# A change to a kernel

A Trainium2 kernel in raw Bass for eight cores. Each change is traced through the code before it is run; then its result is given, and at the end why.

## The inputs

From the reference program:

~~~python
kernel_name = 'mk_decoder_preln_d2_seqx_r2_6e9c13'
~~~

The reference program's inputs, by name, type and shape, before any split over the cores:

~~~text
x: float32 [8, 100, 512]
ctx_768: float32 [8, 722, 384]
L0_attn_time_decay: float32 [512]
L0_attn_time_first: float32 [512]
L0_attn_w_tk: float32 [512, 512]
L0_attn_w_tv: float32 [512, 512]
L0_attn_w_tr: float32 [512, 512]
L0_attn_w_ck: float32 [512, 2048]
L0_attn_w_cv: float32 [2048, 512]
L0_attn_w_cr: float32 [512, 512]
L0_attn_ln1_g: float32 [512]
L0_attn_ln1_b: float32 [512]
L0_attn_ln2_g: float32 [512]
L0_attn_ln2_b: float32 [512]
L0_attn_mix_k: float32 [1, 1, 512]
L0_attn_mix_v: float32 [1, 1, 512]
L0_attn_mix_r: float32 [1, 1, 512]
L0_attn_cmix_k: float32 [1, 1, 512]
L0_attn_cmix_r: float32 [1, 1, 512]
L0_xattn_Wq: float32 [512, 512]
L0_xattn_bq: float32 [512]
L0_xattn_Wk: float32 [384, 512]
L0_xattn_bk: float32 [512]
L0_xattn_Wv: float32 [384, 512]
L0_xattn_bv: float32 [512]
L0_xattn_Wo: float32 [512, 512]
L0_xattn_bo: float32 [512]
L0_ffn_centroids: float32 [8, 512]
L0_ffn_W1: float32 [8, 512, 2048]
L0_ffn_b1: float32 [8, 2048]
L0_ffn_W2: float32 [8, 2048, 512]
L0_ffn_b2: float32 [8, 512]
L1_attn_weight_q: float32 [512, 512]
L1_attn_weight_k: float32 [512, 512]
L1_attn_weight_v: float32 [512, 512]
L1_attn_theta: float32 [512]
L1_xattn_Wq: float32 [512, 1024]
L1_xattn_Wk: float32 [384, 1024]
L1_xattn_Wv: float32 [384, 1024]
L1_xattn_Wo: float32 [1024, 512]
L1_xattn_bo: float32 [512]
L1_ffn_qweights: int32 [6, 512, 512]
L1_ffn_scales: float32 [6, 512, 32]
L1_ffn_biases: float32 [6, 512]
L1_ffn_lora_a: float32 [6, 32, 512]
L1_ffn_lora_b: float32 [6, 512, 32]
L1_ffn_ln_gamma: float32 [3, 512]
L1_ffn_ln_beta: float32 [3, 512]
~~~

## The kernel

This version passes the check below. Parts that the changes do not touch are left out, as marked.

~~~python
from contextlib import ExitStack
import concourse.bass as bass
from concourse import mybir
from concourse.alu_op_type import AluOpType as ALU
F32, F32R, I32 = mybir.dt.float32, mybir.dt.float32r, mybir.dt.int32
ACT = mybir.ActivationFunctionType
AX = mybir.AxisListType
CORES = 8
P = 128
B, S, C = 8, 100, 512
KC = C // P
NKV, CKV = 722, 384
KX = CKV // P
KH = NKV // 2
KPARTS = (slice(0, KH + KH % 2), slice(KH + KH % 2, NKV))
KVC = -(-NKV // P)
KVR = NKV - (KVC - 1) * P
H = 16
FF = 4 * C
E = 8
NJ = FF // C
LAYERS = 6
GROUP, RANK = 16, 32
EPS, NEG_INF, CLAMP = 1e-5, -1e38, 1e4
RING = 7
PAIRS = 3
PROBS = 4
# ... lines 28 to 56 left out
class Steps:
    def __init__(self, eng, sem):
        self.eng, self.sem, self.n = eng, sem, 0
# ... lines 60 to 62 left out
    def settle(self):
        self.eng.wait_ge(self.sem, self.n)
class Core:
    def __init__(self, nc, ctx, d):
        self.nc, self.d, self.ctx = nc, d, ctx
        self.sems = {}
        self.ps = ctx.enter_context(nc.psum_tensor("ps", [P, 8, 512], F32))
# ... lines 70 to 79 left out
        self.ident = sb("ident", [P, P])
# ... lines 81 to 83 left out
        self.nmax = sb("nmax", [S, PROBS, 1])
        self.bound = sb("bound", [S, PROBS, 1])
        self.low_clamp = sb("low_clamp", [S, 1])
        self.rec = sb("rec", [S, H])
        self.rec_t = sb("rec_t", [H, S])
# ... lines 89 to 98 left out
    def shared(self, *all_wanted):
        sets = []
        for wanted in all_wanted:
            with ExitStack() as st:
                sets.append([st.enter_context(self.nc.sbuf_tensor(n, shape, dt)) for n, shape, dt in wanted])
        size = max(sum(-(-4 * np_prod(s[1:]) // 64) * 64 for _, s, _ in wanted) for wanted in all_wanted)
        self.sb(all_wanted[0][0][0] + "_space", [P, size // 4])
        return sets
    def sem(self, name):
        if name not in self.sems:
            self.sems[name] = self.ctx.enter_context(self.nc.semaphore(name))
        return self.sems[name]
    def col(self, name, i=0, n=1):
        return self.par[:, COL[name] + i:COL[name] + i + n]
    def slot(self, b):
        return self.ring[:, b % RING]
    def wait_block(self, eng, b):
        eng.wait_ge(self.load[b % RING], self.loads[b])
    def load_block(self, sp, b):
# ... lines 118 to 120 left out
        sem, d = self.load[b % RING], self.d
        if kind == "w":
            sp.dma_start(self.slot(b), d["w"][d["w_at"][what]].rearrange("p (k n) -> p k n", n=C)).then_inc(sem, 16)
        elif kind == "kv":
            sp.dma_start(self.slot(b)[:, 0:KX], d["kv"][d["kv_at"][what]].rearrange("p (k n) -> p k n", n=C)).then_inc(sem, 16)
        elif kind == "q":
            sp.dma_start(self.slot(b).bitcast(I32), d["qw"][what].rearrange("p (k n) -> p k n", n=C)).then_inc(sem, 16)
        else:
            n = P // GROUP
            for k in range(KC):
                part = d["scales"][what, n * k:n * k + n, :].unsqueeze(1).to_broadcast([n, GROUP, C])
                sp.dma_start(self.slot(b)[:, k], part).then_inc(sem, 16)
def spread(cols, n=S):
    return cols.unsqueeze(2).to_broadcast([cols.shape[0], cols.shape[1], n])
def norm(m, dve, own, src, dst, eps=EPS):
# ... lines 136 to 140 left out
    dve.tensor_scalar(m.mv[:, 1:2], m.mv[:, 1:2], eps, None, ALU.add).then_inc(m.sem("norm_var"), 1)
# ... lines 142 to 146 left out
def keep_warm(m, pe, bank, n):
    for _ in range(n):
        pe.matmul(m.ps[:, bank, 0:P], m.ident[:, :], m.ident[:, :], start=True, stop=True)
def to_channels(m, pe, src, bank, chunks=KC):
    for k in range(chunks):
        last = pe.transpose(m.ps[:, bank, k * S:(k + 1) * S], src[:, k * P:(k + 1) * P], m.ident[0:S, 0:S])
# ... lines 153 to 155 left out
def linear_channels(m, pe, b, src, bank):
    m.wait_block(pe, b)
    for c in range(KC):
        for k in range(KC):
            last = pe.matmul(m.ps[:, bank, c * S:(c + 1) * S], m.slot(b)[:, k, c * P:(c + 1) * P], src[:, k, :],
                             start=k == 0, stop=k == KC - 1)
    return last
def linear_tokens(m, pe, b, src, bank, start=True, stop=True):
    m.wait_block(pe, b)
    for k in range(KC):
        last = pe.matmul(m.ps[0:S, bank, :], src[:, k, :], m.slot(b)[:, k, :], start=start and k == 0, stop=stop and k == KC - 1)
    return last
class TimeMix:
# ... lines 169 to 187 left out
    def tensor_back(self, pe):
        m = self.m
        pe.wait_ge(m.sem("tm_ry"), 1)
        for k in range(KC):
            last = pe.transpose(m.ps[0:S, 3, k * P:(k + 1) * P], self.a[:, 0, k, :], m.ident[:, :])
        last.then_inc(m.sem("tm_back"), 1)
    def gpsimd(self, pool):
        m = self.m
        pool.wait_ge(m.sem("tm_h"), 1)
        for i in range(3):
            pool.tensor_tensor(self.b[:, i], self.h[:, :, 0:S], spread(self.keep[:, i]), ALU.mult).then_inc(m.sem("tm_old"), 1)
    def scalar(self, act, beside):
# ... lines 200 to 202 left out
        act.activation(self.t[:, :, :, :], self.t[:, :, :, :], ACT.Exp).then_inc(m.sem("wkv_exp"), 1)
        act.wait_ge(m.sem("tm_mm"), 2)
        act.activation(self.v[:, :, :], turned(m, 1), ACT.Copy).then_inc(m.sem("tm_v"), 1)
# ... lines 206 to 210 left out
        act.activation(self.t[:, :, :, :], self.t[:, :, :, :], ACT.Exp).then_inc(m.sem("wkv_exp"), 1)
        act.wait_ge(m.sem("tm_mm"), 3)
        act.activation(self.r[:, :, :], turned(m, 2), ACT.Exp, scale=-1.0).then_inc(m.sem("tm_v"), 1)
        beside(3)
        act.wait_ge(m.sem("wkv_diff"), 4)
        act.activation(self.f[:, :, :, :], self.f[:, :, :, :], ACT.Exp).then_inc(m.sem("wkv_exp"), 1)
        beside(4)
    def vector(self, dve, own):
# ... lines 219 to 239 left out
        for i, n in enumerate(("mix_k", "mix_v", "mix_r")):
# ... lines 241 to 243 left out
            dve.tensor_tensor(self.a[:, i], self.a[:, i], self.b[:, i], ALU.add).then_inc(m.sem("tm_mixed"), 1)
# ... lines 245 to 298 left out
        dve.tensor_tensor(self.a[:, 0], f[:, 0], top[:, :, :], ALU.mult).then_inc(m.sem("tm_ry"), 1)
# ... lines 300 to 302 left out
class WideMLP:
    A_BANK, T_BANK, Y_BANK = 0, 2, 4
# ... lines 305 to 315 left out
    def sem(self, n):
        return self.m.sem(f"{self.name}_{n}")
# ... lines 318 to 322 left out
    def high(self, act, i, part=slice(0, KC)):
# ... lines 324 to 331 left out
    def low(self, eng, i):
        m = self.m
        eng.wait_ge(self.sem(f"w_high{i % PAIRS}"), i // PAIRS + 1)
        eng.tensor_tensor(self.pairs[:, i % PAIRS, 1], m.slot(self.raw[i]), self.pairs[:, i % PAIRS, 0].bitcast(F32),
                          ALU.subtract).then_inc(self.sem(f"w_low{i % PAIRS}"), 1)
    def product(self, pe, bank, src, i, start, stop):
        pe.wait_ge(self.sem(f"w_low{i % PAIRS}"), i // PAIRS + 1)
        w = self.pairs[:, i % PAIRS]
        for k in range(KC):
            for a, b in ((0, 0), (1, 0), (0, 1)):
                last = pe.matmul(self.m.ps[0:S, bank, :], src[:, a, k, :], w[:, b, k, :], start=start and k == 0 and a == b,
                                 stop=stop and k == KC - 1 and b == 1)
        return last
    def tensor(self, pe, beside):
        m, n = self.m, self.n
        for s in range(-2, n):
            if s + 2 < n:
                t = s + 2
                if t >= 2:
                    pe.wait_ge(self.sem("evac"), t - 1)
                self.product(pe, self.A_BANK + t % 2, m.xp, self.index[0, t], True, True).then_inc(self.sem("a_mm"), 1)
            for t in (s + 1, s + 2) if s == n - 3 and not self.relu else (s + 1,) if 0 <= s + 1 < n - 1 + self.relu else ():
                pe.wait_ge(self.sem("evac"), t + 1)
                if t >= 2:
                    pe.wait_ge(self.sem("hb"), t - 1)
                to_channels(m, pe, self.hs[:, t % 2], self.T_BANK + t % 2).then_inc(self.sem("turn"), 1)
# ... lines 358 to 365 left out
    def scalar(self, act, between=None):
# ... lines 367 to 369 left out
        def evac(t):
            act.wait_ge(self.sem("a_mm"), t + 1)
            if t >= 2:
                act.wait_ge(self.sem("turn"), t - 1)
            act.activation(self.hs[:, t % 2], m.ps[0:S, self.A_BANK + t % 2, :], ACT.Relu if self.relu else ACT.Copy).then_inc(self.sem("evac"), 1)
        def activate(t):
            if t >= 2:
                act.wait_ge(self.sem("h_low"), t - 1)
            if self.relu:
                act.wait_ge(self.sem("turn"), t + 1)
                act.activation(self.hb[:, t % 2], turned(m, self.T_BANK + t % 2), ACT.Square).then_inc(self.sem("hb"), 1)
# ... lines 381 to 383 left out
            if t in self.fast:
# ... lines 385 to 387 left out
                act.activation(self.hp[:, t % 2, 0], self.hidden(t), ACT.Copy).then_inc(self.sem("h_high"), 1)
# ... lines 389 to 404 left out
    def vector(self, dve, finish, beside):
# ... lines 406 to 408 left out
        def bias(t):
            dve.wait_ge(self.sem("turn"), t + 1)
            if t >= 2:
                dve.wait_ge(self.sem("hg"), t - 1)
            dve.tensor_tensor(self.hb[:, t % 2], turned(m, self.T_BANK + t % 2), spread(m.col("b1", t * KC, KC)),
                              ALU.add).then_inc(self.sem("hb"), 1)
# ... lines 415 to 456 left out
def split_tokens_scalar(m, act, src, ready, name):
    act.wait_ge(*ready)
    act.activation(m.xp[:, 0], src, ACT.Copy).then_inc(m.sem(f"{name}_x_high"), 1)
# ... lines 460 to 462 left out
class ChannelMix:
# ... lines 464 to 487 left out
    def gpsimd(self, pool):
        m = self.m
        pool.wait_ge(m.sem("cm_h"), 1)
        for i in range(2):
            pool.tensor_tensor(self.b[:, 1 + i], self.h[:, :, 0:S], spread(self.keep[:, i]), ALU.mult).then_inc(m.sem("cm_old"), 1)
        self.mlp.low(pool, PAIRS - 1)
    def scalar(self, act, ahead):
# ... lines 495 to 497 left out
        def gate():
            act.wait_ge(m.sem("cm_cr"), 1)
            act.activation(self.gate, m.ps[0:S, self.GATE_BANK, :], ACT.Exp, scale=-1.0).then_inc(m.sem("cm_exp"), 1)
        self.mlp.scalar(act, gate)
    def vector(self, dve, own):
# ... lines 503 to 516 left out
        for i, n in enumerate(("cmix_k", "cmix_r")):
            own(dve.tensor_tensor(self.a[:, 1 + i], self.h[:, :, 1:], spread(m.col(n, 0, KC)), ALU.mult))
            own.settle()
            dve.wait_ge(m.sem("cm_old"), i + 1)
            dve.tensor_tensor(self.a[:, 1 + i], self.a[:, 1 + i], self.b[:, 1 + i], ALU.add).then_inc(m.sem("cm_mixed"), 1)
        split_tokens_vector(m, dve, self.a[:, 1], "L0")
        def gate(s):
# ... lines 524 to 526 left out
            own(dve.tensor_scalar(self.gate, self.gate, 1.0, None, ALU.add))
            own.settle()
            own(dve.reciprocal(self.gate, self.gate))
            own.settle()
        def finish(e):
            dve.wait_ge(m.sem("L0_b_mm"), NJ)
            own(dve.tensor_tensor(self.t[:, :], m.ps[0:S, WideMLP.Y_BANK, :], self.gate, ALU.mult))
            own.settle()
            own(dve.tensor_tensor(m.x[:, :], m.x[:, :], self.t[:, :], ALU.add))
            own.settle()
        self.mlp.vector(dve, finish, gate)
class KeysValues:
    def __init__(self, m, name, D, wk, wv, kt, vv, bias, banks, high=None):
        self.banks, self.highs = banks, high
        self.m, self.name, self.D, self.kt, self.vv, self.bias = m, name, D, kt, vv, bias
        self.w = wk + wv
        KG = 2 * KC
        self.groups = [("k", i, i, g) for i in range(len(wk)) for g in range(KG)]
        self.keys = len(self.groups)
        self.groups += [("v", i, len(wk) + i, r) for i in range(len(wv)) for r in range(KVC)]
        self.done = [max(g + 1 for g, group in enumerate(self.groups) if group[2] == b) for b in range(len(self.w))]
        for b, block in enumerate(self.w):
            m.free[block] = (m.sem(f"{name}_kv_mm"), self.done[b])
    def last_use(self, bank):
        return max([g + 1 for g in range(len(self.groups)) if self.banks[g % len(self.banks)] == bank], default=1)
    def rows(self, r):
        return P if r < KVC - 1 else KVR
    def high(self, act, b):
# ... lines 555 to 558 left out
        act.activation(self.highs[:, b % 2], m.slot(self.w[b])[:, 0:KX], ACT.Copy).then_inc(m.sem(f"{self.name}_w_high"), 1)
# ... lines 560 to 564 left out
    def tensor(self, pe, lo, hi):
# ... lines 566 to 570 left out
        for g in range(lo, hi):
            what, i, b, j = self.groups[g]
# ... lines 573 to 586 left out
            for k in range(KX):
                for pw, pc in passes:
                    first, final = k == 0 and (pw, pc) == passes[0], k == KX - 1 and (pw, pc) == passes[-1]
                    if what == "k":
                        n, c = divmod(j, KC)
                        part = KPARTS[n]
                        last = pe.matmul(m.ps[:, bank, 0:part.stop - part.start], w[pw][:, k, c * P:(c + 1) * P], ctx[pc][:, k, part],
                                         start=first, stop=final)
                    else:
                        last = pe.matmul(m.ps[0:self.rows(j), bank, :], ctx[pc][:, k, j * P:j * P + self.rows(j)], w[pw][:, k, :],
                                         start=first, stop=final)
            last.then_inc(m.sem(f"{self.name}_kv_mm"), 1)
    def scalar(self, act, lo, hi):
        m = self.m
        for g in range(lo, hi):
            what, i, _, j = self.groups[g]
            act.wait_ge(m.sem(f"{self.name}_kv_mm"), g + 1)
            bank = self.banks[g % len(self.banks)]
            if what == "k":
                n, c = divmod(j, KC)
                part = KPARTS[n]
                to, of = self.kt[:, i * KC + c, part], m.ps[:, bank, 0:part.stop - part.start]
                if self.bias:
                    ins = act.activation(to, of, ACT.Identity, bias=m.col("bk", c))
                else:
                    ins = act.activation(to, of, ACT.Copy)
            else:
                if g == self.keys:
                    act.wait_ge(m.sem(f"{self.name}_pad"), 1)
                hs, n = C // self.D, self.rows(j)
                ins = act.activation(self.vv[0:n, j, i * hs:(i + 1) * hs, :],
                                     m.ps[0:n, bank, :].rearrange("p (h d) -> p h d", d=self.D), ACT.Copy)
            ins.then_inc(m.sem(f"{self.name}_kv"), 1)
    def vector_pad(self, dve):
# ... lines 621 to 627 stand in the diff
    def sem(self, n):
        return self.m.sem(f"{self.name}_{n}")
# ... lines 630 to 761 stand in the diff
            if self.clip:
                own(ins)
                own.settle()
                ins = dve.tensor_tensor(m.ot[:, part], m.ot[:, part], spread(m.col("bv", 0, KC)), ALU.add)
            ins.then_inc(self.sem("ot"), 1)
class CrossAttention:
    def __init__(self, m, name, D, wq, wo, kv, biases, pick):
        self.m, self.name, self.D, self.wq, self.wo, self.biases = m, name, D, wq, wo, biases
        self.core = Attention(m, name, D, kv, biases, pick)
        self.parts = len(wq)
        for i in range(self.parts):
            m.free[wq[i]] = (self.sem("q_mm"), i + 1)
            m.free[wo[i]] = (self.sem("out_mm"), i + 1)
    def sem(self, n):
        return self.m.sem(f"{self.name}_{n}")
    def tensor(self, pe, fill):
        m = self.m
        pe.wait_ge(self.sem("norm"), 1)
        to_channels(m, pe, m.xn, 3).then_inc(self.sem("x_turn"), 1)
        fill(0)
        pe.wait_ge(self.sem("xt"), 1)
        for i, b in enumerate(self.wq):
            pe.wait_ge(self.sem("kv"), self.core.kv.last_use(Attention.O_BANK + i))
            linear_channels(m, pe, b, m.xt, Attention.O_BANK + i).then_inc(self.sem("q_mm"), 1)
        self.core.tensor(pe, lambda: fill(1))
        keep_warm(m, pe, Attention.S_BANK + 2, 6)
        for i, b in enumerate(self.wo):
            pe.wait_ge(self.sem("ot"), i + 1)
            linear_tokens(m, pe, b, m.ot[:, i * KC:(i + 1) * KC], 3, i == 0, i == self.parts - 1).then_inc(self.sem("out_mm"), 1)
    def scalar(self, act, fill, extra):
        m = self.m
        act.wait_ge(self.sem("x_turn"), 1)
        act.activation(m.xt[:, :, :], turned(m, 3), ACT.Copy).then_inc(self.sem("xt"), 1)
        fill()
        self.core.scalar(act, extra)
    def vector(self, dve, own, extra=None):
        m = self.m
# ... lines 799 to 814 stand in the diff
        own.settle()
class Experts:
    def __init__(self, m, sb, mlp):
        self.m, self.mlp = m, mlp
        self.cen = sb("cen", [P, KC, E])
        self.b2 = sb("b2", [E, C])
        self.before = sb("before", [S, E, E])
        self.sc, self.rank = (sb(n, [S, E]) for n in ("gate_sc", "gate_rank"))
        self.cmp, self.eq = (sb(n, [S, E, E]) for n in ("gate_cmp", "gate_eq"))
        self.den = sb("gate_den", [S, 1])
        self.gt = sb("gate_t", [E, S])
    def sync(self, sp):
        m = self.m
        sp.dma_start(self.cen[:, :, :], m.d["centroids"]).then_inc(m.sem("gate_load"), 16)
        sp.dma_start(self.b2[:, :], m.d["b2"]).then_inc(m.sem("gate_load"), 16)
        sp.dma_start(self.before[:, :, :], m.d["before"]).then_inc(m.sem("gate_load"), 16)
    def tensor(self, pe):
        m = self.m
        pe.wait_ge(m.sem("moe_norm"), 1)
        to_channels(m, pe, m.xn, 3).then_inc(m.sem("moe_x_turn"), 1)
        keep_warm(m, pe, 7, 5)
        pe.wait_ge(m.sem("moe_xt"), 1)
        pe.wait_ge(m.sem("gate_load"), 48)
        for k in range(KC):
            last = pe.matmul(m.ps[0:S, 7, 0:E], m.xt[:, k, :], self.cen[:, k, :], start=k == 0, stop=k == KC - 1)
        last.then_inc(m.sem("gate_mm"), 1)
        pe.wait_ge(m.sem("moe_x_low"), 1)
        def biases(s):
            if s == 2:
                pe.wait_ge(m.sem("gates"), 1)
                pe.transpose(m.ps[0:E, 7, 0:S], self.rank[:, :], m.ident[0:S, 0:S]).then_inc(m.sem("gate_mm"), 1)
            elif s == 4:
                pe.wait_ge(m.sem("gate_t"), 1)
                pe.matmul(m.ps[0:S, 6, :], self.gt[:, :], self.b2[:, :], start=True, stop=True).then_inc(m.sem("gate_mm"), 1)
        self.mlp.tensor(pe, biases)
    def scalar(self, act):
        m = self.m
        split_tokens_scalar(m, act, turned(m, 3), (m.sem("moe_x_turn"), 1), "moe")
        act.activation(m.xt[:, :, :], turned(m, 3), ACT.Copy).then_inc(m.sem("moe_xt"), 1)
        act.wait_ge(m.sem("gate_mm"), 1)
        act.activation(self.sc[:, :], m.ps[0:S, 7, 0:E], ACT.Exp, scale=-1.0).then_inc(m.sem("gate_exp"), 1)
        act.wait_ge(m.sem("a_exp"), H)
        act.activation(m.nmax[:, 0], m.low_clamp[:, :], ACT.Gelu)
# ... lines 858 to 863 left out
    def vector(self, dve, own, at_end):
# ... lines 865 to 869 left out
        def step(ins):
            own(ins)
            own.settle()
        dve.wait_ge(m.sem("gate_load"), 48)
        dve.wait_ge(m.sem("gate_exp"), 1)
        step(dve.tensor_scalar(sc[:, :], sc[:, :], 1.0, None, ALU.add))
        step(dve.reciprocal(sc[:, :], sc[:, :]))
        mine = sc[:, :].unsqueeze(2).to_broadcast([S, E, E])
        other = sc[:, :].unsqueeze(1).to_broadcast([S, E, E])
        own(dve.tensor_tensor(self.cmp[:, :, :], other, mine, ALU.is_gt))
        step(dve.tensor_tensor(self.eq[:, :, :], other, mine, ALU.is_equal))
        step(dve.tensor_tensor(self.eq[:, :, :], self.eq[:, :, :], self.before[:, :, :], ALU.mult))
        step(dve.tensor_tensor(self.cmp[:, :, :], self.cmp[:, :, :], self.eq[:, :, :], ALU.add))
        step(dve.tensor_reduce(rank[:, :], self.cmp[:, :, :], AX.X, ALU.add))
        step(dve.tensor_scalar(rank[:, :], rank[:, :], 1.5, None, ALU.is_lt))
        step(dve.tensor_tensor(rank[:, :], rank[:, :], sc[:, :], ALU.mult))
        step(dve.tensor_reduce(self.den[:, :], rank[:, :], AX.X, ALU.add))
        step(dve.reciprocal(self.den[:, :], self.den[:, :]))
        dve.tensor_scalar(rank[:, :], rank[:, :], self.den[:, 0:1], None, ALU.mult).then_inc(m.sem("gates"), 1)
        def biases(s):
# ... lines 890 to 892 left out
            elif s == 4:
                dve.wait_ge(m.sem("gate_mm"), 3)
                step(dve.tensor_tensor(m.x[:, :], m.ps[0:S, 6, :], m.x[:, :], ALU.add))
        def finish(e):
# ... lines 897 to 901 left out
            dve.scalar_tensor_tensor(m.x[:, :], m.ps[0:S, WideMLP.Y_BANK + e % 2, :], rank[:, e:e + 1], m.x[:, :],
                                     ALU.mult, ALU.add).then_inc(m.sem("moe_y"), 1)
        self.mlp.vector(dve, finish, biases)
        dve.wait_ge(m.sem("moe_y"), E)
class Retention:
# ... lines 907 to 916 left out
    def tensor(self, pe, between):
# ... lines 918 to 928 left out
        for k in range(KC):
            last = pe.matmul(m.ps[0:S, 3, 0:S], self.k[:, k, :], self.q[:, k, :], start=k == 0, stop=k == KC - 1)
        last.then_inc(m.sem("ret_s_mm"), 1)
# ... lines 932 to 936 left out
    def scalar(self, act, between):
        m = self.m
        act.activation(self.theta[:, :], m.col("theta", 0, KC), ACT.Exp, scale=0.0).then_inc(m.sem("ret_theta"), 1)
        between(0)
        act.wait_ge(m.sem("ret_turn"), 1)
        act.activation(m.xt[:, :, :], turned(m, 3), ACT.Copy).then_inc(m.sem("ret_xt"), 1)
        between(1)
        act.wait_ge(m.sem("ret_mm"), 3)
        act.activation(m.o[:, 0:C], m.ps[0:S, 2, :], ACT.Copy).then_inc(m.sem("ret_v"), 1)
    def vector(self, dve, own, after_norm):
# ... lines 947 to 950 left out
        for i, to in enumerate((self.q, self.k)):
            dve.wait_ge(m.sem("ret_mm"), i + 1)
            dve.tensor_tensor(to[:, :, :], turned(m, i), spread(self.theta[:, :]), ALU.mult).then_inc(m.sem("ret_qk"), 1)
        dve.wait_ge(m.sem("decay_load"), 16)
        dve.wait_ge(m.sem("ret_s_mm"), 1)
        dve.tensor_tensor(self.st[:, :], m.ps[0:S, 3, 0:S], self.decay[:, :], ALU.mult).then_inc(m.sem("ret_s"), 1)
        dve.wait_ge(m.sem("ret_o_mm"), 1)
        own(dve.tensor_tensor(m.x[:, :], m.ps[0:S, 0, :], m.x[:, :], ALU.add))
        own.settle()
class Quantised:
    HALF = 7.5
    Y_BANK, Z_BANK, T_BANK, WARM_BANK = 0, 2, 3, 7
    def __init__(self, m, la, lb, z):
        self.m, self.la, self.lb, self.z = m, la, lb, z
        self.q = [AT["q", i] for i in range(LAYERS)]
        self.s = [AT["scale", i] for i in range(LAYERS)]
# ... lines 967 to 975 left out
    def weight(self, dve, i, part=slice(0, KC)):
        m = self.m
        if part.start == 0:
            m.wait_block(dve, self.q[i])
            m.wait_block(dve, self.s[i])
        q = m.slot(self.q[i])[:, part]
        ins = dve.scalar_tensor_tensor(q, q.bitcast(I32), 7.5, m.slot(self.s[i])[:, part], ALU.subtract, ALU.mult)
        if part.stop == KC:
            ins.then_inc(m.sem("f_weight"), 1)
    def tensor(self, pe):
        m = self.m
        pe.wait_ge(m.sem("lora_load"), 32)
        for i in range(LAYERS):
            even, bank = i % 2 == 0, self.Y_BANK + i % 2
            if even:
                if i > 0:
                    keep_warm(m, pe, self.WARM_BANK, 3)
                pe.wait_ge(m.sem("f_h"), i // 2 + 1)
                to_channels(m, pe, m.xn if i == 0 else m.u, self.T_BANK).then_inc(m.sem("f_turn"), 1)
                keep_warm(m, pe, self.WARM_BANK, 3)
                pe.wait_ge(m.sem("f_xt"), i // 2 + 1)
            else:
                keep_warm(m, pe, self.WARM_BANK, 10)
                pe.wait_ge(m.sem("f_norm"), i // 2 + 1)
                to_channels(m, pe, m.xn, self.T_BANK).then_inc(m.sem("f_turn"), 1)
                keep_warm(m, pe, self.WARM_BANK, 2)
            pe.wait_ge(m.sem("f_weight"), i + 1)
            for k in range(KC):
                if not even:
                    pe.wait_ge(m.sem("f_gelu"), KC * (i // 2) + k + 1)
                if k == KC - 1:
                    for j in range(KC):
                        last = pe.matmul(m.ps[0:RANK, self.Z_BANK, 0:S], self.la[:, i, j, :], m.xt[:, j, :], start=j == 0,
                                         stop=j == KC - 1)
                    last.then_inc(m.sem("f_z_mm"), 1)
# ... lines 1011 to 1014 left out
    def scalar(self, act):
        m = self.m
        for i in range(LAYERS):
            act.wait_ge(m.sem("f_turn"), i + 1)
            if i % 2 == 0:
                act.activation(m.xt[:, :, :], turned(m, self.T_BANK), ACT.Copy).then_inc(m.sem("f_xt"), 1)
            else:
                for k in range(KC):
                    g = (i // 2) * KC + k
                    act.activation(m.xt[:, k, :], m.ps[:, self.T_BANK, k * S:(k + 1) * S], ACT.Gelu, scale=m.col("gamma", g),
                                   bias=m.col("beta", g)).then_inc(m.sem("f_gelu"), 1)
            act.wait_ge(m.sem("f_z_mm"), i + 1)
            act.activation(self.z[0:RANK, :], m.ps[0:RANK, self.Z_BANK, 0:S], ACT.Copy).then_inc(m.sem("f_z"), 1)
    def vector(self, dve, own):
# ... lines 1029 to 1032 left out
        dve.tensor_scalar(self.lb[:, :, :], self.lb[:, :, :], self.HALF, None, ALU.mult).then_inc(m.sem("f_lora"), 1)
        dve.wait_ge(m.sem("f_h"), 1)
        own(dve.tensor_copy(m.u[:, :], m.xn[:, :]))
        own.settle()
        for i in range(LAYERS):
# ... lines 1038 to 1040 left out
            dve.wait_ge(m.sem("f_mm"), i + 1)
            if i % 2 == 0:
                norm(m, dve, own, bank, m.xn[:, :], EPS * self.HALF ** 2).then_inc(m.sem("f_norm"), 1)
                if i == LAYERS - 2:
                    own(dve.tensor_tensor(m.x[:, :], m.x[:, :], m.u[:, :], ALU.add))
                    own.settle()
            elif i < LAYERS - 1:
                dve.scalar_tensor_tensor(m.u[:, :], bank, 1 / self.HALF, m.u[:, :], ALU.mult, ALU.add).then_inc(m.sem("f_h"), 1)
                dve.wait_ge(m.sem("f_h"), i // 2 + 2)
            else:
                dve.scalar_tensor_tensor(m.x[:, :], bank, 1 / self.HALF, m.x[:, :], ALU.mult, ALU.add).then_inc(m.sem("f_out"), 1)
def build(nc, d):
    with ExitStack() as ctx:
        m = Core(nc, ctx, d)
        sb = m.sb
        (pairs,), (kt1, vv1) = m.shared([("pairs", [P, PAIRS, 2, KC, C], F32R)],
                                      [("kt1", [P, 2 * KC, NKV], F32), ("vv1", [P, KVC, H, 64], F32)])
        (kt0, vv0), (lb, m.ctx_high) = m.shared([("kt0", [P, KC, NKV], F32), ("vv0", [P, KVC, H, 32], F32)],
                                                [("lb", [RANK + 1, LAYERS, C], F32), ("ctx_high", [P, KX, NKV], F32R)])
# ... lines 1060 to 1069 stand in the diff
                                      [("kv_high", [P, 2, KX, C], F32R), ("la", [P, LAYERS, KC, RANK], F32)])
        m.spread = m.qh
        pick = sb("pick", [H, 2 * KC, P])
        z = sb("z", [RANK + 1, S])
        tm = TimeMix(m, sb, mixes, state)
        cmix = ChannelMix(m, sb, tm, WideMLP(m, "L0", 1, pairs, hidden, True))
        kv0 = KeysValues(m, "a", 32, [AT["kv", "Wk"]], [AT["kv", "Wv"]], kt0, vv0, True, (6, 5, 7))
        x0 = CrossAttention(m, "a", 32, [AT["w", "Wq"]], [AT["w", "Wo"]], kv0, True, pick)
        moe = Experts(m, sb, WideMLP(m, "moe", E, pairs, hidden, False))
        ret = Retention(m, sb, ret_q, ret_k)
        kv1 = KeysValues(m, "b", 64, [AT["kv", f"xWk{i}"] for i in range(2)], [AT["kv", f"xWv{i}"] for i in range(2)], kt1, vv1, False, (6, 7, 4, 5), kv_high)
        x1 = CrossAttention(m, "b", 64, [AT["w", f"xWq{i}"] for i in range(2)], [AT["w", f"xWo{i}"] for i in range(2)], kv1, False, pick)
        ffn = Quantised(m, la, lb, z)
        HALVES = slice(0, KC // 2), slice(KC // 2, KC)
        N0, N1 = len(kv0.groups), len(kv1.groups)
        CUTS = (0, 3, 4, 6, 8, N1 - 4)
        def heads_load(sp, i):
            sp.dma_start(m.bo_row[:, :], d["bo"][i:i + 1].to_broadcast([S, C])).then_inc(m.sem(f"bo_load{i}"), 16)
            sp.dma_start(pick[:, 0:(i + 1) * KC], d[f"pick{i}"]).then_inc(m.sem(f"pick_load{i}"), 16)
        with nc.Block() as block:
            @block.sync
            def _(sp):
                sp.dma_start(m.x[:, :], d["x"]).then_inc(m.sem("x_load"), 16)
                sp.dma_start(m.ident[:, :], d["ident"]).then_inc(m.sem("const_load"), 16)
                sp.dma_start(m.par[:, :], d["params"]).then_inc(m.sem("param_load"), 16)
                sp.dma_start(m.ctx_t[:, :, KPARTS[0]], d["ctx"][:, :, KPARTS[0]]).then_inc(m.sem("ctx_load0"), 16)
                first = AT["kv", "Wk"]
# ... lines 1097 to 1105 left out
                after = AT["kv", "xWv1"]
# ... lines 1107 to 1116 left out
            def _(pe):
# ... lines 1118 to 1124 left out
                keep_warm(m, pe, 7, 12)
# ... lines 1126 to 1129 left out
                keep_warm(m, pe, ffn.WARM_BANK, 12)
# ... lines 1131 to 1169 left out
            def _(pool):
# ... lines 1171 to 1180 left out
                pool.memset(m.pr[:, :, NKV:], 0.0).then_inc(m.sem("probs_pad"), 1)
# ... lines 1182 to 1199 left out
            def _(dve):
                own = Steps(dve, m.sem("dve_own"))
                dve.memset(m.low_clamp[:, :], -CLAMP).then_inc(m.sem("low_clamp"), 1)
# ... lines 1203 to 1221 left out
def kernel(**inputs):
# ... lines 1223 to 1238 left out
    for i in range(2):
        part = slice(i * C, (i + 1) * C)
        named |= {f"x{n}{i}": a[X1 + n][:, part] for n in ("Wq", "Wk", "Wv")} | {f"xWo{i}": a[X1 + "Wo"][part]}
    def block(what):
# ... lines 1243 to 1246 left out
        part = slice(j * C, (j + 1) * C)
        first, last = (a[L0 + "w_ck"], a[L0 + "w_cv"]) if name == "L0" else (a[F0 + "W1"][e], a[F0 + "W2"][e])
# ... lines 1249 to 1272 left out
    own = [{"x": np.ascontiguousarray(a["x"][c]),
            "ctx": np.ascontiguousarray(a["ctx_768"][c].reshape(NKV, KX, P).transpose(2, 1, 0))} for c in range(CORES)]
# ... lines 1275 to 1282 left out
~~~

## The check

Each version is built for the chip and then run in the instruction-level simulator with its race detector on. The run must end, and the outputs must be finite and agree with the reference within bounds. A version can fail by a data race, a semaphore race, a deadlock, NaN or inf, wrong values, a read of memory that it has not written, or a refusal by the build. The simulator fills memory that was never written with NaN and refuses most reads of bytes that still belong to an earlier tile.

## Change 1, to the kernel above

~~~diff
--- before.py
+++ after.py
@@ -621,7 +621,8 @@
         dve.memset(self.vv[:, KVC - 1], 0.0).then_inc(self.m.sem(f"{self.name}_pad"), 1)
 class Attention:
     S_BANK, T_BANK, O_BANK = 0, 4, 6
-    LAG_T, LAG_O = 3, 4
+    N = H // 2
+    HALF = KVC // 2
     def __init__(self, m, name, D, kv, clip, pick):
         self.m, self.name, self.D, self.kv, self.clip, self.pick = m, name, D, kv, clip, pick
         self.parts = H * D // C
@@ -630,132 +631,173 @@
     def scores(self, h):
         b = self.S_BANK + 2 * (h % 2)
         return self.m.ps[0:S, b:b + 2, 0:KH]
-    def turn_bank(self, h):
-        return self.S_BANK + 2 * (h % 2) if h == H - 2 else self.T_BANK
     def probs(self, h):
         return self.m.pr[:, h % PROBS, 0:NKV].rearrange("s (n k) -> s n k", n=2)
+    def turned_probs(self, h):
+        return self.m.pt_b if h % PROBS == PROBS - 1 else self.m.pt_a[:, h % PROBS]
+    def ready(self):
+        return self.sem("clip" if self.clip else "exp")
     def tensor(self, pe, fill):
         m, D = self.m, self.D
         pe.wait_ge(m.sem("probs_pad"), 1)
-        def score(h):
-            c = h * D // P
-            pe.wait_ge(self.sem("q"), c + 1)
-            if h >= 2:
-                pe.wait_ge(self.sem("exp"), h - 1)
+        def score(p):
+            c, r = divmod(2 * p * D, P)
+            pe.wait_ge(self.sem("q"), (c if self.clip else c // KC) + 1)
+            if p >= 1:
+                pe.wait_ge(self.sem("scores"), 2 * p)
             for n in range(2):
-                last = pe.matmul(self.scores(h)[:, n, :], m.qh[:, h, :], self.kv.kt[:, c, n * KH:(n + 1) * KH],
-                                 start=True, stop=True)
-            last.then_inc(self.sem("s_mm"), 1)
+                for j in range(2):
+                    rows = slice(r + j * D, r + j * D + D)
+                    last = pe.matmul(self.scores(j)[:, n, :], m.qh[rows, c, :], self.kv.kt[rows, c, n * KH:(n + 1) * KH],
+                                     start=True, stop=True)
+                    if n == 1:
+                        last.then_inc(self.sem("s_mm"), 1)
         def turn(h):
-            pe.wait_ge(self.sem("clip" if self.clip else "exp"), h + 1)
-            if h == H - 1:
-                pe.wait_ge(self.sem("pt"), h - 1)
-            elif 1 <= h < H - 2:
-                pe.wait_ge(self.sem("pt"), h)
-            for c in range(KVC):
-                last = pe.transpose(m.ps[:, self.turn_bank(h) + c // 3, (c % 3) * S:(c % 3 + 1) * S],
-                                    m.pr[:, h % PROBS, c * P:(c + 1) * P], m.ident[0:S, 0:S])
-            last.then_inc(self.sem("turn"), 1)
-        def out(h):
-            c, r = divmod(h * D, P)
-            pe.wait_ge(self.sem("pt"), h + 1)
+            pe.wait_ge(self.ready(), h + 1)
+            for n in range(2):
+                if h >= 1:
+                    pe.wait_ge(self.sem(f"pt{n}"), h)
+                for k in range(self.HALF):
+                    c = n * self.HALF + k
+                    last = pe.transpose(m.ps[:, self.T_BANK + n, k * S:(k + 1) * S], m.pr[:, h % PROBS, c * P:(c + 1) * P],
+                                        m.ident[0:S, 0:S])
+                last.then_inc(self.sem("turn"), 1)
+        def out(p):
+            c, r = divmod(2 * p * D, P)
+            pe.wait_ge(self.sem("pt0"), 2 * p + 2)
+            pe.wait_ge(self.sem("pt1"), 2 * p + 2)
             for k in range(KVC):
-                last = pe.matmul(m.ps[r:r + D, self.O_BANK + c // KC, (c % KC) * S:(c % KC + 1) * S], self.kv.vv[:, k, h, :],
-                                 m.pt[:, h % 2, k, :], start=k == 0, stop=k == KVC - 1)
+                for j in range(2):
+                    last = pe.matmul(m.ps[r + j * D:r + j * D + D, self.O_BANK + c // KC, (c % KC) * S:(c % KC + 1) * S],
+                                     self.kv.vv[:, k, 2 * p + j, :], self.turned_probs(2 * p + j)[:, k, :],
+                                     start=k == 0, stop=k == KVC - 1)
             last.then_inc(self.sem("o_mm"), 1)
+        def values():
+            pe.wait_ge(self.sem("kv"), len(self.kv.groups))
+            pe.wait_ge(self.sem("pad"), 1)
         pe.wait_ge(self.sem("kv"), self.kv.keys)
-        for i in range(H + self.LAG_O):
-            if i == 2:
-                fill()
-            if i < H:
-                score(i)
-            if i == self.LAG_T:
-                pe.wait_ge(self.sem("kv"), len(self.kv.groups))
-                pe.wait_ge(self.sem("pad"), 1)
-            if 0 <= i - self.LAG_T < H:
-                turn(i - self.LAG_T)
-            if i == H + self.LAG_O - 1:
-                if self.clip:
-                    keep_warm(m, pe, self.S_BANK + 2, 3)
-                pe.wait_ge(self.sem("rec"), 1)
-                pe.wait_ge(self.sem("pt"), H)
-                pe.transpose(m.ps[0:H, self.T_BANK, 0:S], m.rec[:, :], m.ident[0:S, 0:S]).then_inc(self.sem("rec_turn"), 1)
-            if 0 <= i - self.LAG_O < H:
-                out(i - self.LAG_O)
-        keep_warm(m, pe, self.S_BANK + 2, 2)
+        if self.clip:
+            for i in range(self.N + 2):
+                if i == 1:
+                    fill()
+                if i < self.N:
+                    score(i)
+                if i == 2:
+                    values()
+                if i >= 2:
+                    turn(2 * i - 4)
+                    turn(2 * i - 3)
+                if i >= 3:
+                    out(i - 3)
+        else:
+            for i in range(self.N + 1):
+                if i == 1:
+                    fill()
+                if i < self.N:
+                    score(i)
+                if i == 1:
+                    values()
+                if i >= 2:
+                    out(i - 2)
+                if i >= 1:
+                    turn(2 * i - 2)
+                    turn(2 * i - 1)
+        pe.wait_ge(self.sem("rec"), 1)
+        pe.transpose(m.ps[0:H, self.S_BANK + 2, 0:S], m.rec[:, :], m.ident[0:S, 0:S]).then_inc(self.sem("rec_turn"), 1)
+        keep_warm(m, pe, self.S_BANK + 3, 3)
         pe.wait_ge(self.sem("rec_t"), 1)
         pe.wait_ge(m.sem("pick_load0" if self.clip else "pick_load1"), 16)
         for c in range(self.parts * KC):
             last = pe.matmul(m.ps[:, self.S_BANK + c // KC, (c % KC) * S:(c % KC + 1) * S], self.pick[:, c, :], m.rec_t[:, :],
                              start=True, stop=True)
         last.then_inc(self.sem("spread_mm"), 1)
+        out(self.N - 1)
+    def evacuate(self, eng, h, n):
+        m, half = self.m, self.HALF * S
+        eng.wait_ge(self.sem("turn"), 2 * h + n + 1)
+        if h >= PROBS:
+            eng.wait_ge(self.sem("o_mm"), (h - PROBS) // 2 + 1)
+        to = self.turned_probs(h)[:, n * self.HALF:(n + 1) * self.HALF, :].rearrange("p k s -> p (k s)")
+        return to, m.ps[:, self.T_BANK + n, 0:half]
     def scalar(self, act, extra=None):
         m = self.m
-        def evac(h):
-            act.wait_ge(self.sem("turn"), h + 1)
-            if h >= 2:
-                act.wait_ge(self.sem("o_mm"), h - 1)
-            act.activation(m.pt[:, h % 2].rearrange("p (n k) s -> p n (k s)", n=2),
-                           m.ps[:, self.turn_bank(h):self.turn_bank(h) + 2, 0:3 * S], ACT.Copy).then_inc(self.sem("pt"), 1)
-        for i in range(H + self.LAG_T):
-            if self.clip and i >= self.LAG_T:
-                evac(i - self.LAG_T)
-            if i < H:
-                act.wait_ge(self.sem("max"), i + 1)
-                if i >= PROBS:
-                    act.wait_ge(self.sem("turn"), i - PROBS + 1)
-                nm = m.nmax[:, i % PROBS]
-                if self.clip:
-                    act.activation(m.bound[:, i % PROBS], nm, ACT.Exp, bias=m.low_clamp[:, :]).then_inc(self.sem("bound"), 1)
-                    act.activation(self.probs(i), self.scores(i), ACT.Exp, bias=nm).then_inc(self.sem("exp"), 1)
-                else:
-                    act.activation(self.probs(i), self.scores(i), ACT.Exp, bias=nm, accum_out=m.rec[:, i:i + 1]
-                                   ).then_inc(self.sem("exp"), 1)
-            if extra:
-                extra(i)
+        def evac(h, n):
+            to, of = self.evacuate(act, h, n)
+            act.activation(to, of, ACT.Copy).then_inc(self.sem(f"pt{n}"), 1)
+        def exp(h):
+            nm = m.nmax[:, h % PROBS]
+            if self.clip:
+                if h % 2 == 0:
+                    act.wait_ge(self.sem("max"), h // 2 + 1)
+                    part = slice(h % PROBS, h % PROBS + 2)
+                    act.activation(m.bound[:, part, 0], m.nmax[:, part, 0], ACT.Exp, bias=m.low_clamp[:, :]
+                                   ).then_inc(self.sem("bound"), 1)
+                act.activation(self.probs(h), self.probs(h), ACT.Exp, bias=nm, scale=-1.0).then_inc(self.sem("exp"), 1)
+            else:
+                act.wait_ge(self.sem("scores"), h + 1)
+                act.activation(self.probs(h), self.probs(h), ACT.Exp, bias=nm, scale=-1.0, accum_out=m.rec[:, h:h + 1]
+                               ).then_inc(self.sem("exp"), 1)
+        for i in range(self.N + (2 if self.clip else 1)):
+            for j in range(2):
+                if i < self.N:
+                    exp(2 * i + j)
+                if extra:
+                    extra(2 * i + j)
+            for j in range(2):
+                if self.clip and i >= 2:
+                    evac(2 * i - 4 + j, 0)
+                    evac(2 * i - 4 + j, 1)
+                elif not self.clip and i >= 1:
+                    evac(2 * i - 2 + j, 0)
         for i in range(self.parts):
             act.wait_ge(self.sem("spread_mm"), 1)
             act.activation(m.spread[:, i * KC:(i + 1) * KC], turned(m, self.S_BANK + i), ACT.Copy).then_inc(self.sem("spread"), 1)
     def vector(self, dve, own, extra=None):
         m, D = self.m, self.D
-        def biggest(h):
+        def fetch(h):
             dve.wait_ge(self.sem("s_mm"), h + 1)
             if h >= PROBS:
-                dve.wait_ge(self.sem("exp"), h - PROBS + 1)
-            nm = m.nmax[:, h % PROBS]
-            if not self.clip:
-                dve.tensor_reduce(nm, self.scores(h), AX.XY, ALU.max, negate=True).then_inc(self.sem("max"), 1)
-                return
-            own(dve.tensor_reduce(nm, self.scores(h), AX.XY, ALU.max, negate=True))
-            own.settle()
-            dve.tensor_scalar(nm, nm, -CLAMP, CLAMP, ALU.max, ALU.min).then_inc(self.sem("max"), 1)
+                dve.wait_ge(self.sem("turn"), 2 * (h - PROBS) + 2)
+            least, op = (-CLAMP, ALU.max) if self.clip else (1.0, ALU.mult)
+            dve.tensor_scalar(self.probs(h), self.scores(h), least, None, op, ALU.min, accum_out=m.nmax[:, h % PROBS]
+                              ).then_inc(self.sem("scores"), 1)
+        def limit(p):
+            part = m.nmax[:, 2 * p % PROBS:2 * p % PROBS + 2, 0]
+            dve.wait_ge(self.sem("scores"), 2 * p + 2)
+            dve.tensor_scalar(part, part, CLAMP, None, ALU.min).then_inc(self.sem("max"), 1)
         def clip(h):
             dve.wait_ge(self.sem("exp"), h + 1)
-            dve.wait_ge(self.sem("bound"), h + 1)
-            dve.scalar_tensor_tensor(self.probs(h), self.probs(h), 1.0, m.bound[:, h % PROBS].unsqueeze(2).to_broadcast([S, 2, KH]),
-                                     ALU.min, ALU.max, accum_out=m.rec[:, h:h + 1]).then_inc(self.sem("clip"), 1)
-        def evac(h):
-            dve.wait_ge(self.sem("turn"), h + 1)
-            if h >= 2:
-                dve.wait_ge(self.sem("o_mm"), h - 1)
-            dve.tensor_copy(m.pt[:, h % 2].rearrange("p (n k) s -> p n (k s)", n=2),
-                            m.ps[:, self.turn_bank(h):self.turn_bank(h) + 2, 0:3 * S]).then_inc(self.sem("pt"), 1)
-        for i in range(H + self.LAG_T):
-            if not self.clip and i >= self.LAG_T:
-                evac(i - self.LAG_T)
-            if i < H:
-                biggest(i)
-            if self.clip and 0 < i <= H:
-                clip(i - 1)
-            if i == H:
-                dve.wait_ge(self.sem("clip" if self.clip else "exp"), H)
-                dve.reciprocal(m.rec[:, :], m.rec[:, :]).then_inc(self.sem("rec"), 1)
+            row = m.pr[:, h % PROBS, 0:NKV]
+            dve.tensor_scalar(row, row, m.bound[:, h % PROBS], None, ALU.max, ALU.add, accum_out=m.rec[:, h:h + 1]
+                              ).then_inc(self.sem("clip"), 1)
+        def evac(h, n):
+            to, of = self.evacuate(dve, h, n)
+            dve.tensor_copy(to, of).then_inc(self.sem(f"pt{n}"), 1)
+        def reciprocal():
+            dve.wait_ge(self.ready(), H)
+            dve.reciprocal(m.rec[:, :], m.rec[:, :]).then_inc(self.sem("rec"), 1)
+        for i in range(self.N + 1):
+            for j in range(2):
+                if i < self.N:
+                    fetch(2 * i + j)
+            if self.clip:
+                if i < self.N:
+                    limit(i)
+                if i >= 1:
+                    clip(2 * i - 2)
+                    clip(2 * i - 1)
+            if i == self.N:
+                reciprocal()
+            if not self.clip and i >= 1:
+                evac(2 * i - 2, 1)
+                evac(2 * i - 1, 1)
             if extra:
-                extra(i)
+                extra(2 * i)
+                extra(2 * i + 1)
         dve.wait_ge(self.sem("rec_turn"), 1)
-        dve.tensor_copy(m.rec_t[:, :], m.ps[0:H, self.T_BANK, 0:S]).then_inc(self.sem("rec_t"), 1)
-        dve.wait_ge(self.sem("o_mm"), H)
+        dve.tensor_copy(m.rec_t[:, :], m.ps[0:H, self.S_BANK + 2, 0:S]).then_inc(self.sem("rec_t"), 1)
         for i in range(self.parts):
+            dve.wait_ge(self.sem("o_mm"), self.N // self.parts * (i + 1))
             dve.wait_ge(self.sem("spread"), i + 1)
             part = slice(i * KC, (i + 1) * KC)
             ins = dve.tensor_tensor(m.ot[:, part], turned(m, self.O_BANK + i), m.spread[:, part], ALU.mult)
@@ -799,16 +841,15 @@
         norm(m, dve, own, m.x[:, :], m.xn[:, :]).then_inc(self.sem("norm"), 1)
         dve.wait_ge(m.sem("bo_load0" if self.biases else "bo_load1"), 16)
         own(dve.tensor_tensor(m.x[:, :], m.x[:, :], m.bo_row[:, :], ALU.add))
-        heads = P // self.D
-        mine = m.col(f"own{self.D}", 0, heads).unsqueeze(2).to_broadcast([P, heads, S])
+        scale = -self.D ** -0.5
         for i in range(self.parts):
             dve.wait_ge(self.sem("q_mm"), i + 1)
             q = turned(m, Attention.O_BANK + i)
-            for c in range(KC):
-                h = (i * KC + c) * heads
-                bias = m.col("bq", c) if self.biases else 0.0
-                dve.scalar_tensor_tensor(m.qh[:, h:h + heads, :], q[:, c, :].unsqueeze(1).to_broadcast([P, heads, S]), bias, mine,
-                                         ALU.add, ALU.mult).then_inc(self.sem("q"), 1)
+            if self.biases:
+                for c in range(KC):
+                    dve.tensor_scalar(m.qh[:, c, :], q[:, c, :], m.col("bq", c), scale, ALU.add, ALU.mult).then_inc(self.sem("q"), 1)
+            else:
+                dve.tensor_scalar(m.qh[:, i * KC:(i + 1) * KC, :], q, scale, None, ALU.mult).then_inc(self.sem("q"), 1)
         self.core.vector(dve, own, extra)
         dve.wait_ge(self.sem("out_mm"), self.parts)
         own(dve.tensor_tensor(m.x[:, :], m.ps[0:S, 3, :], m.x[:, :], ALU.add))
@@ -1060,10 +1101,10 @@
         scans = [(n, [P, KC, S], F32) for n in ("tm_k", "tm_v", "tm_r")]
         scans += [(n, [P, KC, S + 1], F32) for n in ("wkv_m", "wkv_q", "wkv_a")]
         scans += [(n, [P, 2, KC, S], F32) for n in ("wkv_t", "wkv_f")] + [("wkv_top", [P, KC, S], F32)]
-        state, (m.pr, m.pt) = m.shared(scans, [("pr", [S, PROBS, KVC * P], F32), ("pt", [P, 2, KVC, S], F32)])
-        mixes, (m.ot, m.qh), (m.o, ret_q, ret_k) = m.shared(
+        state, (m.pr, m.pt_a) = m.shared(scans, [("pr", [S, PROBS, KVC * P], F32), ("pt_a", [P, PROBS - 1, KVC, S], F32)])
+        mixes, (m.ot, m.qh, m.pt_b), (m.o, ret_q, ret_k) = m.shared(
             [(n, [P, 3, KC, S], F32) for n in ("tm_a", "tm_b")],
-            [("ot", [P, 2 * KC, S], F32), ("qh", [P, H, S], F32)],
+            [("ot", [P, 2 * KC, S], F32), ("qh", [P, 2 * KC, S], F32), ("pt_b", [P, KVC, S], F32)],
             [("o", [S, C], F32), ("ret_q", [P, KC, S], F32), ("ret_k", [P, KC, S], F32)])
         hidden, (kv_high, la) = m.shared([("hs", [S, 2, C], F32), ("hb", [P, 2, KC, S], F32), ("hg", [P, 2, KC, S], F32),
                                        ("hp", [P, 2, 2, KC, S], F32R)],
~~~

### Trace

1. The hunks, in order.
   - Constants: `LAG_T, LAG_O` go; `N = H // 2` = 8 and `HALF = KVC // 2` = 3 arrive.
   - `Attention.tensor`: heads go in pairs over row and column tiles; scores in banks 0-3, transposes in banks 4 and 5, outputs in 6 and 7. Semaphore `pt` splits into `pt0`/`pt1`, and `turn` rises twice per head. Reciprocals turn in bank 2.
   - `evacuate` and `scalar`: ACT does exp in place on `pr`. With clip it does both evacuation halves, otherwise half 0.
   - `vector`: `fetch` copies scores to `pr` with a running minimum, raising `scores`; `limit` raises `max`; `clip` no longer waits on `bound`.
   - `CrossAttention.vector`: `qh` becomes eight channel blocks scaled by `-D ** -0.5`.
   - `build`: `pt_a` has three slots, `pt_b` one, `qh` shrinks.

2. Sizes. KVC is 6, so HALF*S is 300 fp32, inside a 512-column bank. The `pr`/`pt_a` set is 12288 + 7232 = 19520 bytes per partition, against a scan set of 17792 that previously set the maximum: growth of 1728. The mixes set is 3200 + 3200 + 2432 = 8832, below the 9600 of `tm_a`/`tm_b`. Growth is small and the total cannot be formed. `m.spread = m.qh` needs at most eight blocks, and `qh` has eight.

3. Signs. The scores arrive negated. With clip, `max(-s, -CLAMP)` is stored and its minimum goes to `nmax`; `limit` takes the minimum with CLAMP, giving minus the clamped maximum. `ACT.Exp` with `scale=-1.0` and `bias=nm` gives exp(min(s, CLAMP) - max). `bound` is exp(nm - CLAMP), which `clip` applies as a floor. The arithmetic agrees.

4. Does dropping the `bound` wait leave `clip` unordered? ACT issues the pair's `bound` before `exp(h)`, and `clip(h)` waits `exp` >= h+1. The Trainium skill (PSUM page) states that the ScalarE queue is strict FIFO, so the later exp's completion covers the earlier write. That closes on order.

5. Slots. `turned_probs` maps h%4 = 0, 1, 2 to `pt_a` and 3 to `pt_b`. Head 4 waits `o_mm` >= 1, which is pair 0, the last reader of slot 0. Head 15 waits `o_mm` >= 6, pair 5, holding heads 10 and 11. Closed. Column tiles in `out` use quadrants r+j*32 or halves r+j*64 on one bank, each with its own `start`, so one does not clear the other's bits. The two row tiles in `score` write different banks.

6. Non-clip pipeline (`b`). PE trip 1 runs `fill`, score(1), values, turn(0), turn(1). ACT trip 1 runs exp(2), exp(3), evac(0,0), evac(1,0). DVE trip 1 runs fetch(2), fetch(3), evac(0,1), evac(1,1). On DVE trip 2, fetch(5) waits `turn` >= 4. For that, turn(1) needs `pt0` >= 1 and `pt1` >= 1, both supplied in trip 1, ahead of head 4's exp and fetch. No cycle arises here.

7. Clip pipeline (`a`, as `x0` passes `biases` True and `Attention` receives it as `clip`). First trips:
   - PE i=0: score(0), `s_mm` to 2. i=1: `fill`, then score(1) waits `scores` >= 2, `s_mm` to 4.
   - DVE i=0: fetch(0), fetch(1), limit(0), `max` = 1. i=1: fetch(2), fetch(3), limit(1), `max` = 2, then clip(0), clip(1).
   - ACT i=0: bound and exp(0), exp(1). i=1: bound and exp(2), exp(3). No evacuation occurs yet, since the condition is `if self.clip and i >= 2`.
   - PE i=2: score(2) waits `scores` >= 4, met; `values()`; turn(0) waits `clip` >= 1, met, with no `pt` wait as h = 0. `turn` = 2.

   All of this can proceed.

8. Can trip 2 go on? DVE at i=2 calls fetch(4), which executes `dve.wait_ge(self.sem("turn"), 2 * (h - PROBS) + 2)` with value 2: met. Next is fetch(5), whose value is 2*1 + 2 = 4, so both halves of turn(1) must be complete.

   PE's turn(1) has `if h >= 1: pe.wait_ge(self.sem(f"pt{n}"), h)`; for n=0 that is `pt0` >= 1.

   `pt0` is raised only by `evac(h, 0)`; in clip mode that is ACT's. DVE calls its `evac` only under `not self.clip`, and then with n = 1.

   ACT's trip 2 issues, in order, exp(4), exp(5), then evac(0,0), evac(0,1). exp(4) is even, so it first executes `act.wait_ge(self.sem("max"), h // 2 + 1)` = 3.

   `max` reaches 3 only at limit(2), which follows fetch(4) and fetch(5) on DVE.

9. Is anything able to break that ring? Its members are ACT at `max` >= 3 (value 2), DVE at `turn` >= 4 (value 2), and PE at `pt0` >= 1 (value 0). ACT's evac(0,0) needs only `turn` >= 1, already true, but it sits behind the blocked exp(4) in ACT's stream. Each engine runs its own instruction stream, as the Trainium skill's architecture page describes, so a later evacuation does not pass a waiting exp.

   Four `pr` slots do not help: heads 4 and 5 reuse the slots of heads 0 and 1, and slot 1 is freed only by turn(1). The old loop put `evac(i - self.LAG_T)` before that trip's exp; the new clip branch puts it after.

   The `extra` calls are left out, but nothing printed raises `a_pt0` or `a_max` elsewhere. The ring needs no particular timing.

10. Remaining places. `extra` now receives indices 0-17 on DVE where it had 0-18, and 0-19 on ACT for clip; its body is left out. The `q` counts match their waits: four for `a`, two for `b`. `a_exp` still reaches 16 for the experts' wait, had the loop finished. `last_use` makes the query projection wait for the last key/value group in its bank, 6 or 7.

11. Weighing: the printed arithmetic, slots and aliases hold, and the second cross-attention is free of the ring. In the first, ACT, DVE and PE stop at heads 4 and 5 on every schedule, before any output exists. Space and the unseen `extra` remain minor uncertainties. The forecast is a hang in attention `a`.

Verdict before the run: it deadlocks (chance of passing: 3 in 100).

### Result

The version deadlocked.

~~~text
DeadlockException: Deadlock detected!
simulate(): machine quiescent with 39 timeline(s) still parked — deadlock:
  core 0 I-101: parked on SemWait { wait: SyncWait { sync_type: semaphore, id: 114, ant_name: Some("a_out_mm"), wait_mode: sem_ge_imm, wait_value: Some(1), wait_reg: None }, receive_overhead_ns: 0 }
  core 0 I-3103: parked on SemWait { wait: SyncWait { sync_type: semaphore, id: 231, ant_name: Some("a_max"), wait_mode: sem_ge_imm, wait_value: Some(3), wait_reg: None }, receive_overhead_ns: 8 }
  core 0 I-3830: parked on SemWait { wait: SyncWait { sync_type: semaphore, id: 234, ant_name: Some("moe_w_high0"), wait_mode: sem_ge_imm, wait_value: Some(1), wait_reg: None }, receive_overhead_ns: 35 }
[cut]
~~~

## Trying a fix

Step 8 found it: I-3103, `a_max` >= 3, is ACT's exp(4). The waits on `a_out_mm` and `moe_w_high0` follow behind it; the rest is cut. Clip evacuations must precede the same trip's exps; no other printed loop shares the ring.

~~~diff
--- before.py
+++ after.py
@@ -739,4 +739,8 @@
                                ).then_inc(self.sem("exp"), 1)
         for i in range(self.N + (2 if self.clip else 1)):
+            if self.clip and i >= 2:
+                for j in range(2):
+                    evac(2 * i - 4 + j, 0)
+                    evac(2 * i - 4 + j, 1)
             for j in range(2):
                 if i < self.N:
@@ -745,8 +749,5 @@
                     extra(2 * i + j)
             for j in range(2):
-                if self.clip and i >= 2:
-                    evac(2 * i - 4 + j, 0)
-                    evac(2 * i - 4 + j, 1)
-                elif not self.clip and i >= 1:
+                if not self.clip and i >= 1:
                     evac(2 * i - 2 + j, 0)
         for i in range(self.parts):
~~~

On trip 2 evac(0) and evac(1) need only clip(0) and clip(1) from trip 1; they release turn(1), fetch(5), limit(2) and exp(4). Later trips repeat this, and `o_mm` >= i - 3 comes from the previous PE trip. No count or size changes. Remaining risks are the left-out `extra` bodies, the space total, the dropped `bound` wait under the detector, and races that the hang hid. Chance of passing: 77 in 100.

The patched version passed the check.

The pass confirms the new ACT order in the simulator; the patched version was not run on a chip. It cures the fault. The try's "must precede the same trip's exps" is stricter than the ring asks: only both halves of `evac` for the trip's first head, `2 * i - 4`, have to stand ahead of the even exp, because `turn(2 * i - 3)` waits for no later evacuation. The forecast's "need only `clip(0)` and `clip(1)`" is too narrow: `values()` also waits on `kv` and `pad`. That the `moe_w_high0` wait follows behind exp(4) rests on the left-out bodies of `high` and `extra`, which makes it likely, not shown.

## Why change 1 failed

An engine's later instruction cannot release a wait ahead of it in the same stream. The code's waits decide the case, with the skill's architecture page, where each engine has its own instruction stream, and its PSUM page, where ScalarE's queue is strict FIFO. Before the change, `evac(i - self.LAG_T)` stood ahead of that trip's exp. A chip would hang too, by those rules; not run.

The trace in hindsight. The forecast of a hang was right, and steps 8 and 9 decided it; both hold. Step 11 is loose about PE: it has issued the scores of heads 4 and 5 and stops in `turn(1)`, at head 1. The sums of step 2 hold as well: 19520 against 17792 is 1728, and the mixes set is 8832.

The space doubt of step 2 is settled in that the failing version built and ran into the simulator. Steps 9 and 10 left the `extra` bodies open. The patched version calls them on ACT with the same indices, 0-19 with clip, in the same order against `exp`, and passes, so they were not the cause. Its pass also supports the arithmetic of step 3, the order that step 4 relies on for `bound`, and the slots of step 5, in the simulator only.

To carry over. When a software pipeline is regrouped from single heads to pairs, list each engine's order in the first trip that reuses a buffer slot, and check that whatever frees the slot is issued on its engine before any wait that depends on that reuse.
